# Attention phase: score-maximum PSUM buffers reshaped into four rooms over three banks, the row-constant transpose moved in with them, and the transpose and its copy rescheduled

A Trainium2 kernel in raw Bass, reviewed for correctness before it was run.

## The reference

~~~python
import numpy as np
import jax
import jax.numpy as jnp
def _softmax(x, axis=-1):
    return jax.nn.softmax(x, axis=axis)
def _gelu(x):
    return jax.nn.gelu(x, approximate=True)
def _silu(x):
    return jax.nn.silu(x)
def _sigmoid(x):
    return jax.nn.sigmoid(x)
def _layernorm(x, axis=-1, eps=1e-05):
    m = jnp.mean(x, axis=axis, keepdims=True)
    v = jnp.var(x, axis=axis, keepdims=True)
    return (x - m) / jnp.sqrt(v + eps)
def _scatter_add(tgt, idx, src, axis=0):
    return tgt.at[idx].add(src)
def _segment_sum(src, seg, n):
    return jax.ops.segment_sum(src, seg, n)
kernel_name = 'mk_prb_d1_jaxref_r4_d99979'
def setup_inputs(seed: int=0):
    np.random.seed(seed)
    _w = jnp.asarray
    def _L0_attn_setup():
        import math
        import jax, jax.numpy as jnp
        import numpy as np
        N_EMBD = 256
        N_HEAD = 16
        HEAD_DIM = N_EMBD // N_HEAD
        def alibi_slopes(n_heads):
            start = 2.0 ** (-2.0 ** (-(math.log2(n_heads) - 3)))
            return np.array([start * start ** i for i in range(n_heads)], dtype=np.float32)
        key = jax.random.key(seed)
        k1, k2, k3 = jax.random.split(key, 3)
        B, T, C = (2, 512, N_EMBD)
        x = jax.random.normal(k1, (B, T, C), dtype=jnp.float32)
        w_attn = jax.random.normal(k2, (3 * C, C), dtype=jnp.float32) * (1.0 / math.sqrt(C))
        w_proj = jax.random.normal(k3, (C, C), dtype=jnp.float32) * (1.0 / math.sqrt(C))
        return {'x': x, 'w_attn': w_attn, 'w_proj': w_proj}
    _L0_attn_in = _L0_attn_setup()
    def _L0_ffn_setup():
        import jax, jax.numpy as jnp
        import numpy as np
        K = 2
        CAP_FACTOR = 1.25
        key = jax.random.key(seed)
        ks = jax.random.split(key, 6)
        B, T, C, H, E = (8, 512, 256, 1024, 8)
        return {'x': jax.random.normal(ks[0], (B, T, C), dtype=jnp.float32), 'Wr': jax.random.normal(ks[1], (C, E), dtype=jnp.float32) * 0.02, 'W1': jax.random.normal(ks[2], (E, C, H), dtype=jnp.float32) * 0.02, 'b1': jax.random.normal(ks[3], (E, H), dtype=jnp.float32) * 0.02, 'W2': jax.random.normal(ks[4], (E, H, C), dtype=jnp.float32) * 0.02, 'b2': jax.random.normal(ks[5], (E, C), dtype=jnp.float32) * 0.02}
    _L0_ffn_in = _L0_ffn_setup()
    _d = {'L0_attn_x': _L0_attn_in['x'], 'L0_attn_w_attn': _L0_attn_in['w_attn'], 'L0_attn_w_proj': _L0_attn_in['w_proj'], 'L0_ffn_Wr': _L0_ffn_in['Wr'], 'L0_ffn_W1': _L0_ffn_in['W1'], 'L0_ffn_b1': _L0_ffn_in['b1'], 'L0_ffn_W2': _L0_ffn_in['W2'], 'L0_ffn_b2': _L0_ffn_in['b2']}
    _x0 = _d['L0_attn_x']
    _d['L0_attn_x'] = jax.random.normal(jax.random.fold_in(jax.random.key(seed), 1), (32, 512, 256), dtype=_x0.dtype)
    del _x0
    return _d
def reference(L0_attn_x, L0_attn_w_attn, L0_attn_w_proj, L0_ffn_Wr, L0_ffn_W1, L0_ffn_b1, L0_ffn_W2, L0_ffn_b2):
    def _L0_attn_ref(x, w_attn, w_proj):
        import math
        import jax, jax.numpy as jnp
        import numpy as np
        N_EMBD = 256
        N_HEAD = 16
        HEAD_DIM = N_EMBD // N_HEAD
        def alibi_slopes(n_heads):
            start = 2.0 ** (-2.0 ** (-(math.log2(n_heads) - 3)))
            return np.array([start * start ** i for i in range(n_heads)], dtype=np.float32)
        B, T, C = x.shape
        H, D = (N_HEAD, HEAD_DIM)
        qkv = x @ w_attn.T
        q, k, v = jnp.split(qkv, 3, axis=-1)
        q = q.reshape(B, T, H, D).transpose(0, 2, 1, 3)
        k = k.reshape(B, T, H, D).transpose(0, 2, 1, 3)
        v = v.reshape(B, T, H, D).transpose(0, 2, 1, 3)
        att = jnp.einsum('bhqd,bhkd->bhqk', q, k) * (1.0 / math.sqrt(D))
        pos = jnp.arange(T)
        rel = pos[None, :] - pos[:, None]
        slopes = jnp.asarray(alibi_slopes(H))[:, None, None]
        causal = rel <= 0
        bias = jnp.where(causal, slopes * rel, -jnp.inf)
        att = att + bias[None]
        att = jax.nn.softmax(att, axis=-1)
        y = jnp.einsum('bhqk,bhkd->bhqd', att, v)
        y = y.transpose(0, 2, 1, 3).reshape(B, T, C)
        return y @ w_proj.T
    def _L0_ffn_ref(x, Wr, W1, b1, W2, b2):
        import jax, jax.numpy as jnp
        import numpy as np
        K = 2
        CAP_FACTOR = 1.25
        B, T, C = x.shape
        E = Wr.shape[1]
        capacity = int(T / E * CAP_FACTOR)
        probs = jax.nn.softmax(x @ Wr, axis=-1)
        topk_probs, topk_experts = jax.lax.top_k(probs, K)
        S = T * K
        e_flat = topk_experts.reshape(B, S)
        p_flat = topk_probs.reshape(B, S)
        x_rep = jnp.repeat(x, K, axis=1)
        onehot = jax.nn.one_hot(e_flat, E, dtype=jnp.int32)
        pos_all = jnp.cumsum(onehot, axis=1) - onehot
        pos = jnp.take_along_axis(pos_all, e_flat[..., None], axis=-1)[..., 0]
        keep = pos < capacity
        pos_c = jnp.minimum(pos, capacity - 1)
        b_idx = jnp.broadcast_to(jnp.arange(B)[:, None], (B, S))
        buf = jnp.zeros((E, B, capacity, C), dtype=x.dtype)
        buf = buf.at[e_flat, b_idx, pos_c].add(x_rep * keep[..., None].astype(x.dtype))
        h = jax.nn.relu(jnp.einsum('ebnc,ech->ebnh', buf, W1) + b1[:, None, None, :])
        y = jnp.einsum('ebnh,ehc->ebnc', h, W2) + b2[:, None, None, :]
        y_tok = y[e_flat, b_idx, pos_c]
        y_tok = y_tok * keep[..., None].astype(x.dtype) * p_flat[..., None]
        out = y_tok.reshape(B, T, K, C).sum(axis=2)
        return out
    x = L0_attn_x
    xn = _layernorm(x, axis=-1)
    x = x + _L0_attn_ref(xn, L0_attn_w_attn, L0_attn_w_proj) + _L0_ffn_ref(xn, L0_ffn_Wr, L0_ffn_W1, L0_ffn_b1, L0_ffn_W2, L0_ffn_b2)
    return x
_drawn_inputs = setup_inputs
def setup_inputs(seed=0):
    import zlib
    import numpy as np
    out = dict(_drawn_inputs(seed))
    spreads = {}
    factors = {'L0_ffn_b1': 34.903, 'L0_ffn_b2': 8.0}
    for name, (base, spread) in spreads.items():
        noise = np.random.default_rng([zlib.crc32(name.encode()), seed]).standard_normal(out[name].shape)
        drawn = base * np.exp(spread * noise) if base else spread * noise
        out[name] = jnp.asarray(drawn.astype(out[name].dtype))
    for name, factor in factors.items():
        out[name] = (out[name] * factor).astype(out[name].dtype)
    return out
~~~

## The kernel before

This version passed the check below.

Parts that the change does not touch are left out, as marked.

~~~python
from contextlib import ExitStack
import concourse.bass as bass
from concourse import mybir
F32 = mybir.dt.float32
F16 = mybir.dt.float16
BF16 = mybir.dt.bfloat16
U32 = mybir.dt.uint32
U16 = mybir.dt.uint16
I32 = mybir.dt.int32
ALU = mybir.AluOpType
ACT = mybir.ActivationFunctionType
AX = mybir.AxisListType
RMAX = bass.bass_isa.ReduceOp.max
P = 128
T, C = 512, 256
NT = T // P
NC = C // P
NH, HD = 16, 16
E, HF = 8, 1024
CAP = int(T / E * 1.25)
NM = HF // P
GB = 4
GS = GB * CAP
H_BANKS = 2
SLOTS = E * CAP
EPS = 1e-5
X_SCALE = 1024.0
ALIBI_UP = 32.0
ROW_UP = 32768.0
HPG = 4
NG = NH // HPG
HALF = NH // 2
LEAD = 6
P_OFF = {0: 0, 1: 512, 3: 896, 2: 1024}
P_LEN = 1280
SCORE_UNITS = ((0,), (1, 3), (2,))
NU = len(SCORE_UNITS)
ROW_ALIBI, ROW_MAX = 64, 96
K_MAXIMA, K_SCORES = 96, 98
BIG = 2.0 ** 100
(M_A, M_P, M_R, V_A, V_P, V_R, A_POW, P_POW, R_POW, A_INV, SQ, QS, KS, S2, S_INV, QROW, Y_SC, ACC_DIV, ACC_SC,
 R_DIV, R_INV, M_1, M_2, M_B, V_1, V_2, V_B, W1_POW, W2_POW, H_POW, UP_DIV, UP_INV, UP_SC, DOWN_DIV, DOWN_SC,
 BOUND) = range(36)
def first_batch(b):
    return isinstance(b, int) and b == 0
def apart(eng):
    eng.nop(nofuse=True)
# ... lines 48 to 53 left out
def attention_phase(nc, top, x, waT, wpT, wr, c_mask, c_kbias, c_ident, c_ident32, c_maskT, xhl_dram, acc_dram,
                    qk_dram, logits, scales):
    NB = x.shape[0]
    x_v = x.rearrange("b (j p) c -> b p j c", p=P)
    with ExitStack() as ctx:
        def sb(name, shape, dt):
            return ctx.enter_context(nc.sbuf_tensor(name, shape, dt))
        def ps(name, shape, dt):
            return ctx.enter_context(nc.psum_tensor(name, shape, dt))
        def sem(name):
            return top.enter_context(nc.semaphore(name))
# ... lines 65 to 82 left out
        xhl = sb("xhl", [P, NT, 2, C], F16)
        xT = sb("xT", [P, 2, NC, T], F16)
        qk_rows = sb("qk_rows", [P, 2, 2, 2, T], F16)
        q_st = sb("q_st", [P, NH, T], F16)
        k_st = sb("k_st", [P, NH, T], F16)
        v_next = sb("v_next", [P, NT, C], F32)
        v_ones = sb("v_ones", [P, NT, NH, 2 * HD], F32)
        maxima = sb("maxima", [P, 2, HPG * NT], F32)
        c_hl = sb("c_hl", [P, 2, 2, HPG * NT], F16)
        c_rows = sb("c_rows", [2 * HPG * NT, 2, P], F16)
        probs = sb("probs", [P, 2, HPG, P_LEN], F32)
        y_sums = sb("y_sums", [P, T], F32)
        y_rec = sb("y_rec", [P, NT, HPG], F32)
        y_nrm = sb("y_nrm", [P, NT, C], F32)
        y_hl = sb("y_hl", [P, 2, NT, C], F16)
        yT = sb("yT", [P, 2, NC, T], F16)
        x_res = sb("x_res", [P, NT, C], F32)
        acc = sb("acc", [P, NT, C], F32)
        ps_max = ps("ps_max", [P, 2, T], F32)
        ps_st = ps("ps_st", [P, 2, T], F32)
        ps_y = ps("ps_y", [P, T], F32)
        ps_c = ps("ps_c", [P, T], F32)
        ps_m = ps("ps_m", [P, 2, T], F32)
        s_w = sem("s_w")
        s_amax = sem("s_amax")
        s_all = sem("s_all")
        s_sc = sem("s_sc")
        s_whi = sem("s_whi")
        s_fill = sem("s_fill")
        s_kb = sem("s_kb")
        with nc.Block() as block:
            @block.sync
            def _(sp):
                for dst, src in ((wa32[:], waT.rearrange("(c p) n -> p c n", p=P)),
                                 (wp32[:], wpT.rearrange("(c p) n -> p c n", p=P)),
                                 (wr32[:], wr.rearrange("(c p) n -> p c n", p=P)),
                                 (mask_q[:], c_mask), (ident[:], c_ident), (ident32[:], c_ident32), (mask_k[:].bitcast(U16), c_maskT[0]),
                                 (identb[:].bitcast(U16), c_maskT[1])):
                    sp.dma_start(dst, src).then_inc(s_w, 16)
                sp.wait_ge(s_fill, 3)
                sp.dma_start(k_st[ROW_ALIBI:ROW_ALIBI + 3, :, :], c_kbias).then_inc(s_kb, 16)
                sp.wait_ge(s_kb, 16)
                sp.wait_ge(s_w, 8 * 16)
            @block.vector
            def _(dve):
# ... lines 128 to 139 left out
                dve.wait_ge(s_sc, own.next())
                dve.tensor_scalar(sc(SQ), sc(A_POW), 2.0 ** 6, 1024.0, ALU.mult, ALU.min).then_inc(s_sc, 1)
                dve.wait_ge(s_sc, own.next())
                dve.tensor_scalar(sc(Y_SC), sc(A_POW), 2.0 ** 7, None, ALU.mult).then_inc(s_sc, 1)
# ... lines 144 to 153 left out
                dve.wait_ge(s_sc, own.next())
                for dst, src in ((ACC_SC, ACC_DIV), (R_INV, R_DIV), (A_INV, A_INV), (S_INV, S2)):
                    dve.reciprocal(sc(dst), sc(src)).then_inc(s_sc, 1)
                    dve.wait_ge(s_sc, own.next())
# ... lines 158 to 171 left out
                rows = slice(ROW_ALIBI, ROW_ALIBI + 3)
                dve.tensor_scalar(q_st[rows], q_st[rows], sc(QROW, ROW_ALIBI, ROW_ALIBI + 3), None,
                                  ALU.add).then_inc(s_sc, 1)
            @block.gpsimd
            def _(pool):
                pool.memset(q_st[:], 0.0).then_inc(s_fill, 1)
                pool.memset(k_st[:], 0.0).then_inc(s_fill, 1)
                pool.wait_ge(s_fill, 2)
                pool.memset(k_st[ROW_MAX:ROW_MAX + 2], ROW_UP).then_inc(s_fill, 1)
                pool.wait_ge(s_fill, 3)
                pool.memset(v_ones[:], 1.0).then_inc(s_fill, 1)
# ... lines 183 to 185 left out
            def _(act):
                act.wait_ge(s_sc, 17)
                act.activation(wa[:, 0], wa32[:], ACT.Copy, scale=sc(A_POW)).then_inc(s_whi, 1)
                act.activation(wp[:, 0], wp32[:], ACT.Copy, scale=sc(P_POW)).then_inc(s_whi, 1)
                for c in range(NC):
                    act.activation(wrs[:, c, 0, :], wr32[:, c, :], ACT.Copy, scale=sc(R_POW)).then_inc(s_whi, 1)
        x_landed = sem("x_landed")
        xs_made = sem("xs_made")
# ... lines 194 to 211 left out
        m_ready = sem("m_ready")
        m_done = sem("m_done")
        c_split = sem("c_split")
        c_turned = sem("c_turned")
        c_kept = sem("c_kept")
        c_in = [sem(f"c_in{g}") for g in range(NG)]
        st_ready = sem("st_ready")
        exp_done = sem("exp_done")
        pv_ready = sem("pv_ready")
        y_kept = sem("y_kept")
# ... lines 222 to 232 left out
        UNITS = NH * NT
        STU = NH * NU
        ROOT_STEPS = 16
        def run_turns(eng, turn):
# ... lines 237 to 239 left out
            turn(NB - 2, norm=False)
            turn(NB - 1, norm=False, front=False)
        def ahead(i, h, front):
            if h + LEAD < NH:
                return i, h + LEAD
            return (i + 1, h + LEAD - NH) if front else None
        with nc.Block() as block:
            @block.sync
            def _(sp):
# ... lines 249 to 265 left out
                def stack_qk(b, g):
                    if not first_batch(b):
                        sp.wait_ge(st_ready, STU * (b - 1) + (g + 1) * HPG * NU)
                        apart(sp)
                    sp.wait_ge(qk_stored[g // 2], 64 * (b + 1))
                    heads = slice(g % 2 * HPG, (g % 2 + 1) * HPG)
                    for qk, stack in ((0, q_st), (1, k_st)):
                        rows = qk_dram[b, g // 2, qk].rearrange("n (d h) t -> (n d) h t", h=HALF)
                        sp.dma_start(stack[0:3 * HD, g * HPG:(g + 1) * HPG, :], rows[:, heads, :]
                                     ).then_inc(qk_stacked[g], 16)
                def rows_c(b, g):
                    sp.wait_ge(c_kept, 4 * b + g + 1)
                    for part in range(2):
                        n = HPG * NT
                        sp.dma_start(q_st[ROW_MAX + part:ROW_MAX + part + 1, g * HPG:(g + 1) * HPG, :]
                                     .rearrange("o h (t q) -> o (h t) q", q=P),
                                     c_rows[part * n:(part + 1) * n, g % 2, :]).then_inc(c_in[g], 16)
                def load_res(b):
                    if not first_batch(b):
                        sp.wait_ge(p_kept, 2 * b)
                    sp.dma_start(x_res[:], x_v[b]).then_inc(xr_landed, 16)
                def store_acc(b):
                    for n in range(2):
                        sp.wait_ge(p_kept, 2 * b + n + 1)
                        sp.dma_start(acc_dram[b, :, 2 * n:2 * n + 2], acc[:, 2 * n:2 * n + 2]).then_inc(acc_stored, 16)
                def turn(i, first=False, norm=True, front=True):
                    if not first:
                        stack_qk(i, 3)
                    if front:
                        store_xhl(i + 1)
                    if norm:
# ... lines 297 to 299 left out
                    rows_c(i, 1)
                    if front:
                        store_q(i + 1, 0)
                        store_k(i + 1, 0)
                        stack_qk(i + 1, 0)
                    rows_c(i, 2)
                    if front:
                        store_q(i + 1, 1)
                        store_k(i + 1, 1)
                        stack_qk(i + 1, 1)
                    rows_c(i, 3)
                    if not first:
                        store_acc(i - 1)
                    if front:
                        stack_qk(i + 1, 2)
                        rows_c(i + 1, 0)
# ... lines 316 to 330 left out
            def _(pool):
# ... lines 332 to 364 left out
                def place_v(b):
# ... lines 366 to 369 left out
                    pool.tensor_copy(v_ones[:, :, :, 0:HD], v_next[:].rearrange("p j (h d) -> p j h d", d=HD)
                                     ).then_inc(v_placed, 1)
                def turn(i, first=False, norm=True, front=True):
                    place_v(i)
                    if not first:
# ... lines 375 to 384 left out
            def _(dve):
                LN_STEPS = 2 * NT + 2
# ... lines 387 to 416 left out
                def keep_xt(b):
                    dve.wait_ge(t_ready, 2 * b + 2)
                    dve.tensor_copy(xT[:, 1], ps_m[:, 1, :].bitcast(F16).rearrange("p (c t) -> p c t", c=NC)
                                    ).then_inc(xt_lo, 1)
                def keep_logits(b):
                    dve.wait_ge(r_ready, b + 1)
                    dve.tensor_reduce(logits[:, b], ps_m[:, 0, 0:NT * 2 * E].rearrange("p (j l e) -> p j e l", j=NT, l=2),
                                      AX.X, ALU.add).then_inc(r_kept, 1)
                def low_qk(b, n):
                    h, qk = n // 2, n % 2
                    dve.wait_ge(qk_hi, 4 * b + n + 1)
                    dve.scalar_tensor_tensor(qk_rows[:, h, qk, 1, :], ps_m[:, 1 - qk, :], sc(KS if qk else QS),
                                             qk_rows[:, h, qk, 0, :], ALU.mult, ALU.subtract).then_inc(qk_lo, 1)
                def maximum(b, h, qt):
                    g, j = h // HPG, h % HPG
                    dve.wait_ge(m_ready, UNITS * b + h * NT + qt + 1)
                    apart(dve)
                    n = (qt + 1) * P
                    dve.tensor_tensor_reduce(out=ps_max[:, qt % 2, 0:n], in0=ps_max[:, qt % 2, 0:n],
                                             in1=mask_q[:, T - n:T], scale=1.0, scalar=-3e38, op0=ALU.add, op1=ALU.max,
                                             accum_out=maxima[:, g % 2, j * NT + qt:j * NT + qt + 1]
                                             ).then_inc(m_done, 1)
                def negate(b, g):
                    dve.wait_ge(m_done, UNITS * b + (g + 1) * HPG * NT)
                    if g >= 2 or not first_batch(b):
                        dve.wait_ge(c_turned, 4 * b + g - 1)
                    dve.tensor_scalar(c_hl[:, g % 2, 0], maxima[:, g % 2], -1.0 / ROW_UP, None, ALU.mult
                                      ).then_inc(c_split, 1)
                    dve.wait_ge(c_split, 2 * (4 * b + g) + 1)
                    dve.scalar_tensor_tensor(c_hl[:, g % 2, 1], maxima[:, g % 2], -1.0 / ROW_UP, c_hl[:, g % 2, 0],
                                             ALU.mult, ALU.subtract).then_inc(c_split, 1)
                def normalise(b, g):
                    if g == 0 and not first_batch(b):
                        dve.wait_ge(y_split, 2 * b)
                    dve.wait_ge(y_turned, 4 * b + g + 1)
                    rows = ps_y[:].rearrange("p (t j s d) -> p t j s d", t=NT, j=HPG, s=2)
                    dve.reciprocal(y_rec[:], rows[:, :, :, 1, 0]).then_inc(y_rec_made, 1)
# ... lines 454 to 463 left out
                def add_input(b, n):
# ... lines 465 to 469 left out
                    dve.scalar_tensor_tensor(acc[:, 2 * n:2 * n + 2], ps_m[:, 1 - n, :].rearrange("p (j c) -> p j c", c=C),
                                             sc(ACC_SC), x_res[:, 2 * n:2 * n + 2], ALU.mult, ALU.add
                                             ).then_inc(p_kept, 1)
                def between(i, h, first, norm, front):
                    if front:
                        if h == 1:
                            keep_xt(i + 1)
# ... lines 477 to 489 left out
                    if norm:
# ... lines 491 to 494 left out
                        if h == 10:
                            scale_x(i + 2)
                def turn(i, first=False, norm=True, front=True):
                    for h in range(NH):
                        head = ahead(i, h, front)
                        for qt in range(NT):
                            if qt == 2:
                                between(i, h, first, norm, front)
                            if head:
                                maximum(*head, qt)
                        if head and head[1] % HPG == HPG - 1:
                            negate(head[0], head[1] // HPG)
                statistics(0)
                guess(0)
# ... lines 509 to 516 left out
                for h in range(LEAD):
                    for qt in range(NT):
                        maximum(0, h, qt)
                    if h == HPG - 1:
                        negate(0, 0)
# ... lines 522 to 527 left out
            def _(act):
                def keep_xt(b):
                    act.wait_ge(t_ready, 2 * b + 1)
                    act.activation(xT[:, 0], ps_m[:, 0, :].bitcast(F16).rearrange("p (c t) -> p c t", c=NC), ACT.Copy
                                   ).then_inc(xt_hi, 1)
                def keep_yt(b):
                    act.wait_ge(yt_ready, 2 * b + 1)
                    act.activation(yT[:, 0], ps_m[:, 0, :].bitcast(F16).rearrange("p (c t) -> p c t", c=NC), ACT.Copy
                                   ).then_inc(yt_hi, 1)
                def high_qk(b, n):
                    h, qk = n // 2, n % 2
                    act.wait_ge(qk_ready, 4 * b + n + 1)
                    if not first_batch(b):
                        act.wait_ge(qk_stored[h], 64 * b)
                    act.activation(qk_rows[:, h, qk, 0, :], ps_m[:, 1 - qk, :], ACT.Copy, scale=sc(KS if qk else QS)
                                   ).then_inc(qk_hi, 1)
                def keep_v(b, n):
                    act.wait_ge(v_ready, 2 * b + n + 1)
                    if not first_batch(b):
                        act.wait_ge(v_placed, b)
                    act.activation(v_next[:, 2 * n:2 * n + 2], ps_m[:, 1 - n, :].rearrange("p (j c) -> p j c", c=C),
                                   ACT.Copy, scale=sc(A_INV)).then_inc(v_kept, 1)
                def keep_c(b, g):
                    act.wait_ge(c_turned, 4 * b + g + 1)
                    if g >= 2:
                        act.wait_ge(c_in[g - 2], 32 * (b + 1))
                    elif not first_batch(b):
                        act.wait_ge(c_in[g + 2], 32 * b)
                    act.activation(c_rows[:, g % 2, :], ps_c[0:2 * HPG * NT, 0:P // 2].bitcast(F16), ACT.Copy
                                   ).then_inc(c_kept, 1)
                def exps(b, h):
                    g, j = h // HPG, h % HPG
                    if j == 0 and (g >= 2 or not first_batch(b)):
                        act.wait_ge(pv_ready, 4 * b + g - 1)
                    for u in range(NU):
                        n = h * NU + u
                        act.wait_ge(st_ready, STU * b + n + 1)
                        size = min(T, P_LEN - u * T)
                        act.activation(probs[:, g % 2, j, u * T:u * T + size], ps_st[:, n % 2, 0:size], ACT.Exp,
                                       scale=sc(S_INV)).then_inc(exp_done, 1)
                def keep_y(b, g):
                    act.wait_ge(pv_ready, 4 * b + g + 1)
                    if g or not first_batch(b):
                        act.wait_ge(y_turned, 4 * b + g)
                    act.activation(y_sums[:], ps_y[:], ACT.Copy).then_inc(y_kept, 1)
                def turn(i, first=False, norm=True, front=True):
                    for h in range(NH):
                        head = ahead(i, h - 1, front)
                        if head and head[1] % HPG == HPG - 1:
                            keep_c(head[0], head[1] // HPG)
                        exps(i, h)
                        if front:
                            if h == 0:
                                keep_xt(i + 1)
                            if h in (3, 4, 6, 7):
                                high_qk(i + 1, (3, 4, 6, 7).index(h))
                            if h in (14, 15):
                                keep_v(i + 1, h - 14)
                        if h == 1 and not first:
                            keep_y(i - 1, 3)
                        if h in (5, 10, 13):
                            keep_y(i, (5, 10, 13).index(h))
                        if h == 9 and not first:
                            keep_yt(i - 1)
                keep_xt(0)
                for n in range(4):
                    high_qk(0, n)
                for n in range(2):
                    keep_v(0, n)
                keep_c(0, 0)
                run_turns(act, turn)
                keep_y(NB - 1, 3)
                keep_yt(NB - 1)
            @block.tensor
            def _(pe):
# ... lines 603 to 618 left out
                def transpose_x(b, quarter):
                    if quarter == 0 and not first_batch(b):
                        pe.wait_ge(v_kept, 2 * b)
                    if quarter % 2 == 0:
# ... lines 623 to 638 left out
                def qk(b, n, quarter):
                    h, is_k = n // 2, n % 2
                    if quarter == 0 and n >= 2:
                        pe.wait_ge(qk_lo, 4 * b + n - 1)
                    if quarter == 0 and n == 1:
                        pe.wait_ge(r_kept, b + 1)
                    at = is_k * C + h * P
# ... lines 646 to 649 left out
                def values(b, n, quarter, first=False):
# ... lines 651 to 657 left out
                    if quarter == 3:
                        last.then_inc(v_ready, 1)
                def transpose_y(b, front, quarter):
                    if quarter == 0:
                        if front:
                            pe.wait_ge(qk_lo, 4 * (b + 2) + 4)
                        elif b == NB - 1:
                            pe.wait_ge(p_kept, 2 * b)
                        else:
                            pe.wait_ge(v_kept, 2 * (b + 2))
                    if quarter % 2 == 0:
                        pe.wait_ge(y_split, 2 * b + quarter // 2 + 1)
                    last = transpose_rows(lambda part: y_hl[:, part], quarter)
                    if quarter % 2 == 1:
                        last.then_inc(yt_ready, 1)
                def project(b, n, quarter):
                    if quarter == 0:
                        pe.wait_ge(yt_hi, b + 1)
                        pe.wait_ge(yt_lo, b + 1)
                    last = row_products(ps_m[:, 1 - n], lambda l, c, j: yT[:, l, c, (2 * n + j) * P:(2 * n + j + 1) * P],
                                        lambda r, c: wp[:, r, c, :], quarter)
                    if quarter == 3:
                        last.then_inc(p_ready, 1)
                def score_maxima(b, h, qt):
                    u = h * NT + qt
                    if u % (HPG * NT) == 0:
                        pe.wait_ge(qk_stacked[h // HPG], 32 * (b + 1))
                    if u >= 2 or not first_batch(b):
                        pe.wait_ge(m_done, UNITS * b + u - 1)
                    n = (qt + 1) * P
                    pe.matmul(ps_max[:, qt % 2, 0:n], q_st[0:K_MAXIMA, h, qt * P:n], k_st[0:K_MAXIMA, h, 0:n],
                              start=True, stop=True).then_inc(m_ready, 1)
                def turn_c(b, g):
                    pe.wait_ge(c_split, 2 * (4 * b + g) + 2)
                    if g >= 1 or not first_batch(b):
                        pe.wait_ge(c_kept, 4 * b + g)
                    pe.transpose(ps_c[0:2 * HPG * NT, 0:P // 2].bitcast(F16),
                                 c_hl[:, g % 2].rearrange("p l n -> p (l n)"), ident[:]).then_inc(c_turned, 1)
                def scores(b, h, u):
                    n = h * NU + u
                    if n % (HPG * NU) == 0:
                        pe.wait_ge(c_in[h // HPG], 32 * (b + 1))
                    if n >= 2 or not first_batch(b):
                        pe.wait_ge(exp_done, STU * b + n - 1)
                    for kt in SCORE_UNITS[u]:
                        at, size = P_OFF[kt] - u * T, T - kt * P
                        pe.matmul(ps_st[:, n % 2, at:at + size], k_st[0:K_SCORES, h, kt * P:(kt + 1) * P],
                                  q_st[0:K_SCORES, h, kt * P:T], start=True, stop=False, skip_group_check=True)
                        last = pe.matmul(ps_st[:, n % 2, at:at + P], identb[:], mask_k[:], start=False, stop=True,
                                         skip_group_check=True)
                    last.then_inc(st_ready, 1)
                def weighted_sums(b, g, quarter):
                    if quarter == 0:
                        pe.wait_ge(exp_done, STU * b + (g + 1) * HPG * NU)
                        if g == 0:
                            pe.wait_ge(v_placed, b + 1)
                        if g >= 1 or not first_batch(b):
                            pe.wait_ge(y_normed, 4 * b + g)
                    kt = quarter
                    for j in range(HPG):
                        last = pe.matmul(ps_y[32 * j:32 * j + 32, kt * P:T], v_ones[:, kt, g * HPG + j, :],
                                         probs[:, g % 2, j, P_OFF[kt]:P_OFF[kt] + T - kt * P],
                                         start=(kt == 0), stop=(kt == NT - 1), skip_group_check=True)
                    if quarter == 3:
                        last.then_inc(pv_ready, 1)
                def turn_y(b, g, quarter):
# ... lines 724 to 727 left out
                    if quarter == 3:
                        last.then_inc(y_turned, 1)
                def between(i, h, quarter, first, front):
                    if front:
                        if h == 0:
                            transpose_x(i + 1, quarter)
# ... lines 734 to 739 left out
                    if not first:
                        if h == 1:
                            weighted_sums(i - 1, 3, quarter)
                        if h == 2:
                            turn_y(i - 1, 3, quarter)
                        if h == 9:
                            transpose_y(i - 1, front, quarter)
                        if h in (11, 12):
                            project(i - 1, h - 11, quarter)
                    if h in (5, 10, 13):
                        weighted_sums(i, (5, 10, 13).index(h), quarter)
                    if h in (6, 11, 14):
                        turn_y(i, (6, 11, 14).index(h), quarter)
                def turn(i, first=False, norm=True, front=True):
                    for h in range(NH):
                        head, head_before = ahead(i, h, front), ahead(i, h - 1, front)
                        for qt in range(NT):
                            if head:
                                score_maxima(*head, qt)
                            if qt == 0 and head_before and head_before[1] % HPG == HPG - 1:
                                turn_c(head_before[0], head_before[1] // HPG)
                            if qt < NU:
                                scores(i, h, qt)
                            between(i, h, qt, first, front)
                for quarter in range(4):
                    transpose_x(0, quarter)
                for quarter in range(4):
                    router(0, quarter)
                for n in range(4):
                    for quarter in range(4):
                        qk(0, n, quarter)
                for n in range(2):
                    for quarter in range(4):
                        values(0, n, quarter, first=True)
                for h in range(LEAD):
                    for qt in range(NT):
                        score_maxima(0, h, qt)
                    if h == HPG:
                        turn_c(0, 0)
# ... lines 779 to 788 left out
def routing_phase(nc, top, w1, b1T, w2, b2, c_tri, c_erank, c_erow, c_brow, logits, scales, pos_slot, weight, row_of,
                  w1s, w2s, b1s, b2b):
    NB = logits.shape[1]
    N = NB * NT
    with ExitStack() as ctx:
        def sb(name, shape, dt):
            return ctx.enter_context(nc.sbuf_tensor(name, shape, dt))
        def sem(name):
            return top.enter_context(nc.semaphore(name))
# ... lines 798 to 800 left out
        RING = 4
# ... lines 802 to 814 left out
        ps_pos = ctx.enter_context(nc.psum_tensor("ps_pos", [P, N * E], F32))
# ... lines 816 to 829 left out
        with nc.Block() as block:
# ... lines 831 to 859 left out
            def _(act):
                act.wait_ge(s_route, 1)
                act.activation(t1[:], t0[:], ACT.Exp, scale=sc(R_INV)).then_inc(s_exp, 1)
                act.wait_ge(s_pow, 1)
                for e in range(E):
                    act.activation(w1s[:, 0, :, e, :], stage[:, e].rearrange("p (c h) -> p c h", c=NC), ACT.Copy,
                                   scale=sc(W1_POW)).then_inc(s_hi, 1)
                act.wait_ge(s_c, 6 * 16)
                act.activation(b1s[:], b1s[:], ACT.Copy, scale=sc(H_POW)).then_inc(s_b1, 1)
                act.wait_ge(s_pow, 2)
                for e in range(E):
                    act.wait_ge(s_w2[e % RING], 16 * ((E + e) // RING + 1))
                    if e == 0:
                        act.wait_ge(s_lo, E)
                    act.activation(w2s[:, 0, :, e, :], ring[:, e % RING].rearrange("p (k n) -> p k n", k=NM), ACT.Copy,
                                   scale=sc(W2_POW)).then_inc(s_hi, 1)
            @block.tensor
            def _(pe):
# ... lines 878 to 881 left out
                for at in range(0, N * E, 512):
                    to = min(at + 512, N * E)
                    pe.matmul(ps_pos[:, at:to], tri[:, 0], flat_taken[:, at:to], start=True, stop=False)
                    last = pe.matmul(ps_pos[:, at:to], tri[:, 1], flat_before[:, at:to], start=False, stop=True)
                last.then_inc(s_pos, 1)
            @block.vector
            def _(dve):
# ... lines 889 to 964 left out
                dve.wait_ge(s_own, own.next())
                ps = pos_slot[:].rearrange("p b j e -> p (b j) e")
                lgf = logits.rearrange("p b j e -> p (b j) e")
                dve.scalar_tensor_tensor(lgf, t0[:], 1.0, t1[:], ALU.add, ALU.mult).then_inc(s_own, 1)
                dve.wait_ge(s_own, own.next())
                dve.tensor_scalar(ps, lgf, -1.0, None, ALU.add).then_inc(s_own, 1)
                own.next()
                dve.tensor_scalar(t0[:], t0[:], float(CAP - 1), None, ALU.min).then_inc(s_own, 1)
                dve.wait_ge(s_own, own.next())
                dve.tensor_tensor(t0[:], t0[:], row(erow[:]), ALU.add).then_inc(s_own, 1)
# ... lines 975 to 1015 left out
def expert_phase(nc, top, c_iota, xhl_dram, acc_dram, y_dram, out, scales, spare, pos_slot, weight,
                 row_of, w1s, w2s, b1s, b2b):
    NB = pos_slot.shape[1]
    NQ = NB // GB
    assert NQ % 2 == 0
    out_v = out.rearrange("b (j p) c -> b p j c", p=P)
    TILES = ((0, P), (P, 2 * P), (2 * P, GS))
    NTI = len(TILES)
    MH = NM // 2
    with ExitStack() as ctx:
        def sb(name, shape, dt):
            return ctx.enter_context(nc.sbuf_tensor(name, shape, dt))
        def ps(name, shape, dt):
            return ctx.enter_context(nc.psum_tensor(name, shape, dt))
        def sem(name):
            return top.enter_context(nc.semaphore(name))
# ... lines 1032 to 1042 left out
        acc = spare[:, 0:NT * C].rearrange("p (j c) -> p j c", c=C)
        ps_x = ps("ps_x", [P, 2, 512], F32)
        ps_h = ps("ps_h", [P, H_BANKS, 512], F32)
        ps_o = ps("ps_o", [P, 3, 512], F32)
        b_const = sem("b_const")
        xg_landed = [sem(f"xg_landed{n}") for n in range(2)]
# ... lines 1049 to 1065 left out
        with nc.Block() as block:
            @block.sync
            def _(sp):
                def load_x(q, bb):
                    n = 4 * q + bb
                    if bb >= 2 or not first_batch(q):
                        sp.wait_ge(d_ready, 8 * (n - 1))
                    sp.dma_start(xg[:, bb % 2], xhl_dram[n]).then_inc(xg_landed[bb % 2], 16)
                def load_acc(q, bb):
                    n = 4 * q + bb
                    if bb or not first_batch(q):
                        sp.wait_ge(out_stored, 16 * n)
                    sp.dma_start(acc, acc_dram[n]).then_inc(acc_landed, 16)
                def store_y(q, odd, e):
                    if e == 0 and not first_batch(q):
                        sp.wait_ge(o_stored, NTI * E * 16 * q)
                    for t, (lo, hi) in enumerate(TILES):
# ... lines 1083 to 1088 left out
                def turn(q, odd, first=False, last=False):
# ... lines 1090 to 1096 left out
                    for e in range(1, E):
                        store_y(q, odd, e - 1)
                        if not first and e % 2 == 0:
                            store_out(q - 1, e // 2 - 1)
                            load_acc(q - 1, e // 2)
# ... lines 1102 to 1119 left out
            def _(pool):
                def high_h(q, e):
                    for n in range(NM // 2):
                        k = NM // 2 * (E * q + e) + n
                        if n % 2 == 0 and (e or not first_batch(q)):
                            if n == 0:
                                pool.wait_ge(halves, E * q + e)
# ... lines 1127 to 1158 left out
            def _(act):
# ... lines 1160 to 1167 left out
                def hidden(q, e):
                    for m in range(NM):
# ... lines 1170 to 1173 left out
                        act.activation(relu[:, m % 4], ps_h[:, (NM * e + m) % H_BANKS, 0:GS], ACT.Relu,
                                       bias=b1s[:, e, m:m + 1], scale=sc(UP_SC)).then_inc(relued, 1)
                def turn(q, odd, first=False, last=False):
                    for bb in range(GB):
# ... lines 1178 to 1327 left out
def program(nc, x, waT, wpT, wr, w1, b1T, w2, b2, c_mask, c_kbias, c_ident, c_ident32, c_maskT, c_tri, c_erank, c_erow, c_brow,
            c_iota, out):
    NB = x.shape[0]
    xhl_dram = nc.dram_tensor("xhl_scratch", [NB, P, NT, 2, C], F16, kind="Internal").ap()
    acc_dram = nc.dram_tensor("acc_scratch", [NB, P, NT, C], F32, kind="Internal").ap()
    qk_dram = nc.dram_tensor("qk_scratch", [NB, 2, 2, 3, P, T], F16, kind="Internal").ap()
    y_dram = [nc.dram_tensor(f"y_scratch{n}", [E * GS, C], F32, kind="Internal").ap() for n in range(2)]
    with ExitStack() as top:
        def lasting(name, shape, dt):
            return top.enter_context(nc.sbuf_tensor(name, shape, dt))
# ... lines 1338 to 1353 left out
def constants(nb):
# ... lines 1355 to 1369 left out
    return {
# ... lines 1371 to 1376 left out
        "c_erank": np.tile(np.arange(E, 0, -1, dtype=np.float32), (P, 1)),
        "c_erow": np.tile(np.arange(E, dtype=np.float32) * GS, (P, 1)),
        "c_brow": np.tile(np.array([b % GB * CAP for b in range(nb)], np.float32), (P, 1)),
        "c_iota": np.tile(np.arange(CAP, dtype=np.float16), (P, 1)),
# ... lines 1381 to 1385 left out
def kernel(L0_attn_x, L0_attn_w_attn, L0_attn_w_proj, L0_ffn_Wr, L0_ffn_W1, L0_ffn_b1, L0_ffn_W2, L0_ffn_b2):
# ... lines 1387 to 1402 left out
    aps = {name: nc.dram_tensor(name, a.shape, mybir.dt.from_np(a.dtype), kind="ExternalInput").ap()
           for name, a in arrays.items()}
    out = nc.dram_tensor("out", x.shape, mybir.dt.from_np(x.dtype), kind="ExternalOutput").ap()
# ... lines 1406 to 1409 left out
~~~

## The change

The score-maxima matmuls alternated between two PSUM banks, so TensorE could run only two query tiles ahead of VectorE. The four query tiles need 128, 256, 384 and 512 columns, so the change gives each tile its own room. It packs these rooms and the small transpose of the row constants into the three banks that `ps_max` and `ps_c` used together. TensorE may then run a whole head ahead. The transpose moves to the third quarter of a head and its ScalarE copy moves between two exponentials, so neither engine stalls on the negated maxima.

~~~diff
--- before.py
+++ after.py
@@ -97,13 +97,14 @@
         y_hl = sb("y_hl", [P, 2, NT, C], F16)
         yT = sb("yT", [P, 2, NC, T], F16)
         x_res = sb("x_res", [P, NT, C], F32)
         acc = sb("acc", [P, NT, C], F32)
-        ps_max = ps("ps_max", [P, 2, T], F32)
+        ps_max = ps("ps_max", [P, 3, T], F32)
         ps_st = ps("ps_st", [P, 2, T], F32)
         ps_y = ps("ps_y", [P, T], F32)
-        ps_c = ps("ps_c", [P, T], F32)
         ps_m = ps("ps_m", [P, 2, T], F32)
+        max_room = [ps_max[:, 0, 0:P], ps_max[:, 0, P:3 * P], ps_max[:, 1, P:4 * P], ps_max[:, 2, 0:T]]
+        c_room = ps_max[0:2 * HPG * NT, 1, 0:P // 2]
         s_w = sem("s_w")
         s_amax = sem("s_amax")
         s_all = sem("s_all")
         s_sc = sem("s_sc")
@@ -431,9 +432,9 @@
                     g, j = h // HPG, h % HPG
                     dve.wait_ge(m_ready, UNITS * b + h * NT + qt + 1)
                     apart(dve)
                     n = (qt + 1) * P
-                    dve.tensor_tensor_reduce(out=ps_max[:, qt % 2, 0:n], in0=ps_max[:, qt % 2, 0:n],
+                    dve.tensor_tensor_reduce(out=max_room[qt], in0=max_room[qt],
                                              in1=mask_q[:, T - n:T], scale=1.0, scalar=-3e38, op0=ALU.add, op1=ALU.max,
                                              accum_out=maxima[:, g % 2, j * NT + qt:j * NT + qt + 1]
                                              ).then_inc(m_done, 1)
                 def negate(b, g):
@@ -552,31 +553,31 @@
                     if g >= 2:
                         act.wait_ge(c_in[g - 2], 32 * (b + 1))
                     elif not first_batch(b):
                         act.wait_ge(c_in[g + 2], 32 * b)
-                    act.activation(c_rows[:, g % 2, :], ps_c[0:2 * HPG * NT, 0:P // 2].bitcast(F16), ACT.Copy
+                    act.activation(c_rows[:, g % 2, :], c_room.bitcast(F16), ACT.Copy
                                    ).then_inc(c_kept, 1)
-                def exps(b, h):
+                def exps(b, h, u):
                     g, j = h // HPG, h % HPG
-                    if j == 0 and (g >= 2 or not first_batch(b)):
+                    if j == 0 and u == 0 and (g >= 2 or not first_batch(b)):
                         act.wait_ge(pv_ready, 4 * b + g - 1)
-                    for u in range(NU):
-                        n = h * NU + u
-                        act.wait_ge(st_ready, STU * b + n + 1)
-                        size = min(T, P_LEN - u * T)
-                        act.activation(probs[:, g % 2, j, u * T:u * T + size], ps_st[:, n % 2, 0:size], ACT.Exp,
-                                       scale=sc(S_INV)).then_inc(exp_done, 1)
+                    n = h * NU + u
+                    act.wait_ge(st_ready, STU * b + n + 1)
+                    size = min(T, P_LEN - u * T)
+                    act.activation(probs[:, g % 2, j, u * T:u * T + size], ps_st[:, n % 2, 0:size], ACT.Exp,
+                                   scale=sc(S_INV)).then_inc(exp_done, 1)
                 def keep_y(b, g):
                     act.wait_ge(pv_ready, 4 * b + g + 1)
                     if g or not first_batch(b):
                         act.wait_ge(y_turned, 4 * b + g)
                     act.activation(y_sums[:], ps_y[:], ACT.Copy).then_inc(y_kept, 1)
                 def turn(i, first=False, norm=True, front=True):
                     for h in range(NH):
-                        head = ahead(i, h - 1, front)
-                        if head and head[1] % HPG == HPG - 1:
-                            keep_c(head[0], head[1] // HPG)
-                        exps(i, h)
+                        head_before = ahead(i, h - 1, front)
+                        for u in range(NU):
+                            exps(i, h, u)
+                            if u == 1 and head_before and head_before[1] % HPG == HPG - 1:
+                                keep_c(head_before[0], head_before[1] // HPG)
                         if front:
                             if h == 0:
                                 keep_xt(i + 1)
                             if h in (3, 4, 6, 7):
@@ -681,18 +682,18 @@
                 def score_maxima(b, h, qt):
                     u = h * NT + qt
                     if u % (HPG * NT) == 0:
                         pe.wait_ge(qk_stacked[h // HPG], 32 * (b + 1))
-                    if u >= 2 or not first_batch(b):
-                        pe.wait_ge(m_done, UNITS * b + u - 1)
+                    if u >= NT or not first_batch(b):
+                        pe.wait_ge(m_done, UNITS * b + u - NT + 1)
                     n = (qt + 1) * P
-                    pe.matmul(ps_max[:, qt % 2, 0:n], q_st[0:K_MAXIMA, h, qt * P:n], k_st[0:K_MAXIMA, h, 0:n],
+                    pe.matmul(max_room[qt], q_st[0:K_MAXIMA, h, qt * P:n], k_st[0:K_MAXIMA, h, 0:n],
                               start=True, stop=True).then_inc(m_ready, 1)
                 def turn_c(b, g):
                     pe.wait_ge(c_split, 2 * (4 * b + g) + 2)
                     if g >= 1 or not first_batch(b):
                         pe.wait_ge(c_kept, 4 * b + g)
-                    pe.transpose(ps_c[0:2 * HPG * NT, 0:P // 2].bitcast(F16),
+                    pe.transpose(c_room.bitcast(F16),
                                  c_hl[:, g % 2].rearrange("p l n -> p (l n)"), ident[:]).then_inc(c_turned, 1)
                 def scores(b, h, u):
                     n = h * NU + u
                     if n % (HPG * NU) == 0:
@@ -755,9 +756,9 @@
                         head, head_before = ahead(i, h, front), ahead(i, h - 1, front)
                         for qt in range(NT):
                             if head:
                                 score_maxima(*head, qt)
-                            if qt == 0 and head_before and head_before[1] % HPG == HPG - 1:
+                            if qt == 2 and head_before and head_before[1] % HPG == HPG - 1:
                                 turn_c(head_before[0], head_before[1] // HPG)
                             if qt < NU:
                                 scores(i, h, qt)
                             between(i, h, qt, first, front)
~~~

## The check

The check is the build for the chip, then a run in the instruction-level simulator with its race detector on. The run must end, and the outputs must be finite and agree with the reference within bounds. The ways it can end:

A. it passes
B. a data race: two accesses to the same memory (SBUF, PSUM or DRAM) that nothing orders, a PSUM bank conflict among them
C. a semaphore race: a wait that different increments can meet, or an increment or clear that is not ordered with a wait and can change what the wait sees
D. deadlock or hang: instructions wait on each other for ever, whether the build finds the cycle, the simulator stops, or the run times out
E. NaN or inf turns up in an output or on the way
F. wrong values: finite, but they differ from the reference by more than the check allows
G. a read of memory that was never written or still holds another tile's data, or an access out of bounds
H. the build refuses the kernel: no space, an operand or instruction that the hardware rules do not allow, or a check of the builder such as low-precision accumulation
I. the chip stops the program with an error

## The review, before the run

**PSUM space.** Before: 2 (`ps_max`) + 2 (`ps_st`) + 1 (`ps_y`) + 1 (`ps_c`) + 2 (`ps_m`) = 8 banks. After: 3 + 2 + 1 + 2 = 8. It fits.

**Shapes.** The rooms are 128, 256, 384 and 512 columns wide, which equals `n = (qt + 1) * P` for each tile. Each lies inside one bank. `c_room` is 32 partitions by 64 fp32 columns, or 128 as fp16, as before. It ends at column 64 of bank 1, and room 2 starts at column 128. No bytes overlap.

**Reuse of a room by its own tile.** The PE waits `m_done >= UNITS * b + u - NT + 1`, so unit u-4 has finished. That unit is the last user of the same room. This holds for `u < NT` in later batches too. It is correct by bytes.

**Sharing of banks (least trusted).** Rooms 0 and 1 are both in bank 0, over all 128 partitions.
- For head h, `score_maxima(b, h, 1)` has u = 4h+1 and waits only for m_done = 4(h-1)+2, which is tile 1 of the previous head.
- Nothing makes it wait for `maximum(b, h, 0)`, which reads and writes `max_room[0]` in the same bank.
- In the first head of batch 0, `u >= NT` is false and there is no `m_done` wait at all. The PE issues tiles 0, 1, 2 and 3 back to back, while VectorE starts on tile 0 as soon as `m_ready` is 1.
- So a 256-column PE write into bank 0 is unordered with a VectorE read and write of bank 0. The old code put tiles 0 and 1 in different banks and waited for u-2.

Bank 1 has the same trouble.
- In a turn the PE issues `score_maxima(*head, 2)` and then `turn_c`. `turn_c` waits for `c_split` and `c_kept`, and neither covers the maximum of the current head's tile 2.
- VectorE works on `max_room[2]` while the PE writes `c_room` in partitions 0–31 of that bank.
- `keep_c` on ScalarE then reads `c_room`, ordered only by `c_turned`. It can meet VectorE on room 2, or the next head's PE write there.

The Trainium skill's page on PSUM says that two engines in one bank and 32-partition quadrant at once collide even on disjoint columns, and that guards must go by bank. The shown code otherwise keeps to this. `ps_c` held a whole bank for 64 columns, and `keep_xt` splits ScalarE and VectorE over two `ps_m` banks.

**Written bits.** `start=True` for room 1 clears the bits of room 0 but not its data. Every maxima matmul is a closed group and nothing accumulates there. `scores` already has two starts in one bank before a read. Safe.

**Deadlock.**
- `turn_c` at `qt == 2` needs `negate` of the previous head, which VectorE reaches with maxima already issued.
- ScalarE blocks in `keep_c` after exponentials 0 and 1. The PE needs only work earlier than those before `turn_c`. `scores(i, h, 2)` needs exponential 0.
- The shown `between` steps at h = 2, 6, 10 and 14 depend on ScalarE work from earlier heads, such as `keep_y` at 1, 5 and 13.
- With `front=False`, `head` is None at h = 10, but the `turn_c` test uses only `head_before`. ScalarE uses the same test. No cycle found.

**Counts.** `exp_done` still rises three times a head, `c_kept` and `c_turned` once a group, and `m_done` once a unit. The `pv_ready` wait moved to `u == 0` and still comes before the first write of the `probs` half.

**Buffers `c_rows`, `c_hl`, `maxima`.** Their waits are unchanged and still cover reuse two groups later.

**Numerics.** The operands and arithmetic are the same. Uninitialised reads: each room is read only after a matmul of the same width.

The outcome depends on whether bank sharing is checked by bank. If only bytes count, the version should pass.

Chances: A 27%, B 64%, C 2%, D 3%, E 1%, F 1%, G 1%, H 1%, I 0%.

Forecast: B

## The result

The version failed with a data race.

~~~text
PsumBankConflict: PSUM bank conflict (core 0): DVE READ(ps_max) and the earlier PE WRITE(ps_max) both use PSUM bank 0, partitions 0-31, and nothing orders them: the earlier instruction is PE instruction #82 and engine DVE is only synchronized with PE instructions through #81. Two engines may not access one 2048-byte PSUM bank within the same 32-partition quadrant at the same time, reads included and whether or not their bytes overlap (here partitions 0-127 on PE and 0-127 on DVE): the bank is one single-ported RAM per partition and the hardware does not arbitrate. On trn2 the NEFF runs to completion and NRT reports TRAINIUM_NC_ERROR_TYPE_PSUM_COLLISION (NRT_EXEC_COMPLETED_WITH_ERR, code 1004), a colliding read can return corrupted data and a colliding Activation or DVE write is mostly dropped; measured for every pairing of a PE write, an Activation read or write and a DVE read or write in one block, clean across quadrants and across banks. Order the two with a semaphore wait, or put them on different banks. (neuron-cc's scheduler fences such pairs, in a pass concourse does not run; Tile serializes the accesses to each PSUM bank.)
Prior Instruction I-2888 :  PE Matmult out=[dt.float32@ps_max_set+128:[[1536, 128], [1, 256]]] in=[dt.float16@k_st_set:[[8192, 96], [1, 256]], dt.float16@q_st_set+128:[[8192, 96], [1, 128]]] start_tensor_calc=True stop_tensor_calc=True tile_size=(128, 128) tile_position=(0, 0)  update:S[m_ready]++1
Current Instruction I-819 : DVE TENSOR_TENSOR_REDUCE_ADD_MAX out=[dt.float32@ps_max_set:[[1536, 128], [1, 128]], dt.float32@maxima_set:[[32, 128], [1, 1]]] in=[dt.float32@ps_max_set:[[1536, 128], [1, 128]], dt.float32@mask_q_set+384:[[512, 128], [1, 128]], -300000000000000000000000000000000000000, 1] isa_opcode=174 verify=True op_name=TENSOR_TENSOR_REDUCE_ADD_MAX rd1_en=True subdim=0 shape=CustomDveShape.TTSS imm2=0.0 row=1 perf_max=0 stateful=False 
~~~

## The repair

A later version passed the same check. Against the failing version:

~~~diff
--- before.py
+++ after.py
@@ -92,24 +92,23 @@
         c_rows = sb("c_rows", [2 * HPG * NT, 2, P], F16)
         probs = sb("probs", [P, 2, HPG, P_LEN], F32)
         y_sums = sb("y_sums", [P, T], F32)
         y_rec = sb("y_rec", [P, NT, HPG], F32)
         y_nrm = sb("y_nrm", [P, NT, C], F32)
         y_hl = sb("y_hl", [P, 2, NT, C], F16)
         yT = sb("yT", [P, 2, NC, T], F16)
         x_res = sb("x_res", [P, NT, C], F32)
         acc = sb("acc", [P, NT, C], F32)
-        ps_max = ps("ps_max", [P, 3, T], F32)
+        ps_max = ps("ps_max", [P, 2, T], F32)
         ps_st = ps("ps_st", [P, 2, T], F32)
         ps_y = ps("ps_y", [P, T], F32)
+        ps_c = ps("ps_c", [P, T], F32)
         ps_m = ps("ps_m", [P, 2, T], F32)
-        max_room = [ps_max[:, 0, 0:P], ps_max[:, 0, P:3 * P], ps_max[:, 1, P:4 * P], ps_max[:, 2, 0:T]]
-        c_room = ps_max[0:2 * HPG * NT, 1, 0:P // 2]
         s_w = sem("s_w")
         s_amax = sem("s_amax")
         s_all = sem("s_all")
         s_sc = sem("s_sc")
         s_whi = sem("s_whi")
         s_fill = sem("s_fill")
         s_kb = sem("s_kb")
         with nc.Block() as block:
             @block.sync
@@ -427,19 +426,19 @@
                     h, qk = n // 2, n % 2
                     dve.wait_ge(qk_hi, 4 * b + n + 1)
                     dve.scalar_tensor_tensor(qk_rows[:, h, qk, 1, :], ps_m[:, 1 - qk, :], sc(KS if qk else QS),
                                              qk_rows[:, h, qk, 0, :], ALU.mult, ALU.subtract).then_inc(qk_lo, 1)
                 def maximum(b, h, qt):
                     g, j = h // HPG, h % HPG
                     dve.wait_ge(m_ready, UNITS * b + h * NT + qt + 1)
                     apart(dve)
                     n = (qt + 1) * P
-                    dve.tensor_tensor_reduce(out=max_room[qt], in0=max_room[qt],
+                    dve.tensor_tensor_reduce(out=ps_max[:, qt % 2, 0:n], in0=ps_max[:, qt % 2, 0:n],
                                              in1=mask_q[:, T - n:T], scale=1.0, scalar=-3e38, op0=ALU.add, op1=ALU.max,
                                              accum_out=maxima[:, g % 2, j * NT + qt:j * NT + qt + 1]
                                              ).then_inc(m_done, 1)
                 def negate(b, g):
                     dve.wait_ge(m_done, UNITS * b + (g + 1) * HPG * NT)
                     if g >= 2 or not first_batch(b):
                         dve.wait_ge(c_turned, 4 * b + g - 1)
                     dve.tensor_scalar(c_hl[:, g % 2, 0], maxima[:, g % 2], -1.0 / ROW_UP, None, ALU.mult
                                       ).then_inc(c_split, 1)
@@ -548,19 +547,19 @@
                         act.wait_ge(v_placed, b)
                     act.activation(v_next[:, 2 * n:2 * n + 2], ps_m[:, 1 - n, :].rearrange("p (j c) -> p j c", c=C),
                                    ACT.Copy, scale=sc(A_INV)).then_inc(v_kept, 1)
                 def keep_c(b, g):
                     act.wait_ge(c_turned, 4 * b + g + 1)
                     if g >= 2:
                         act.wait_ge(c_in[g - 2], 32 * (b + 1))
                     elif not first_batch(b):
                         act.wait_ge(c_in[g + 2], 32 * b)
-                    act.activation(c_rows[:, g % 2, :], c_room.bitcast(F16), ACT.Copy
+                    act.activation(c_rows[:, g % 2, :], ps_c[0:2 * HPG * NT, 0:P // 2].bitcast(F16), ACT.Copy
                                    ).then_inc(c_kept, 1)
                 def exps(b, h, u):
                     g, j = h // HPG, h % HPG
                     if j == 0 and u == 0 and (g >= 2 or not first_batch(b)):
                         act.wait_ge(pv_ready, 4 * b + g - 1)
                     n = h * NU + u
                     act.wait_ge(st_ready, STU * b + n + 1)
                     size = min(T, P_LEN - u * T)
                     act.activation(probs[:, g % 2, j, u * T:u * T + size], ps_st[:, n % 2, 0:size], ACT.Exp,
@@ -677,28 +676,28 @@
                         pe.wait_ge(yt_lo, b + 1)
                     last = row_products(ps_m[:, 1 - n], lambda l, c, j: yT[:, l, c, (2 * n + j) * P:(2 * n + j + 1) * P],
                                         lambda r, c: wp[:, r, c, :], quarter)
                     if quarter == 3:
                         last.then_inc(p_ready, 1)
                 def score_maxima(b, h, qt):
                     u = h * NT + qt
                     if u % (HPG * NT) == 0:
                         pe.wait_ge(qk_stacked[h // HPG], 32 * (b + 1))
-                    if u >= NT or not first_batch(b):
-                        pe.wait_ge(m_done, UNITS * b + u - NT + 1)
+                    if u >= 2 or not first_batch(b):
+                        pe.wait_ge(m_done, UNITS * b + u - 1)
                     n = (qt + 1) * P
-                    pe.matmul(max_room[qt], q_st[0:K_MAXIMA, h, qt * P:n], k_st[0:K_MAXIMA, h, 0:n],
+                    pe.matmul(ps_max[:, qt % 2, 0:n], q_st[0:K_MAXIMA, h, qt * P:n], k_st[0:K_MAXIMA, h, 0:n],
                               start=True, stop=True).then_inc(m_ready, 1)
                 def turn_c(b, g):
                     pe.wait_ge(c_split, 2 * (4 * b + g) + 2)
                     if g >= 1 or not first_batch(b):
                         pe.wait_ge(c_kept, 4 * b + g)
-                    pe.transpose(c_room.bitcast(F16),
+                    pe.transpose(ps_c[0:2 * HPG * NT, 0:P // 2].bitcast(F16),
                                  c_hl[:, g % 2].rearrange("p l n -> p (l n)"), ident[:]).then_inc(c_turned, 1)
                 def scores(b, h, u):
                     n = h * NU + u
                     if n % (HPG * NU) == 0:
                         pe.wait_ge(c_in[h // HPG], 32 * (b + 1))
                     if n >= 2 or not first_batch(b):
                         pe.wait_ge(exp_done, STU * b + n - 1)
                     for kt in SCORE_UNITS[u]:
                         at, size = P_OFF[kt] - u * T, T - kt * P
~~~

## Which parts matter

Each of these was run through the same check:

- only the part of the repair at lines 436 to 436 (from `dve.tensor_tensor_reduce(out=max_room[qt], in0=max_room[qt],`) of the failing version: failed with a data race, as before
- only the part of the repair at lines 686 to 689 (from `if u >= NT or not first_batch(b):`) of the failing version: read memory that it had not written, or went out of bounds ("RuntimeError: Attempt to read data for psum tensor ps_max (id: 1) accessed memory that's uninitialized")

## Why

**The fault.** The first of these two definitions puts the maxima of query tiles 0 and 1 into one PSUM bank:

`max_room = [ps_max[:, 0, 0:P], ps_max[:, 0, P:3 * P], ps_max[:, 1, P:4 * P], ps_max[:, 2, 0:T]]`

`c_room = ps_max[0:2 * HPG * NT, 1, 0:P // 2]`

Rooms 0 and 1 are columns 0–127 and 128–383 of bank 0. The new wait reaches only as far as each room's own previous use:

`if u >= NT or not first_batch(b):`
`pe.wait_ge(m_done, UNITS * b + u - NT + 1)`

In the first head of batch 0, u is 0 to 3, so TensorE does not wait for `m_done` at all.

**Order of events.** The operands identify the tiles.
- The PE write starts at `ps_max_set+128` with 256 columns. It reads `q_st_set+128` and `k_st_set` at offset 0, so it is head 0, tile 1.
- The DVE read starts at `ps_max_set` with 128 columns. Its mask is at +384 and its output goes to `maxima_set` at offset 0, so it is tile 0.
- TensorE writes room 0, raises `m_ready`, and goes on to room 1.
- VectorE needs only `m_ready` at 1 for tile 0. It is therefore synchronized through PE instruction #81, while #82 writes the same bank on the same partitions.

The offsets do not give the batch. A number as low as 82 fits the lead-in of batch 0, whose first head has no `m_done` wait.

**Later heads.** The `m_done` wait falls short there too.
- Tile 1 of head h has u = 4h+1 and waits for `m_done` = 4h−2. Tile 0 of the same head needs 4h+1.
- Tile 0 of head h waits for 4h−3. Tile 1 of head h−1 finishes at 4h−2.

**A second sharing, in bank 1.** Room 2 and `c_room` share that bank. `turn_c` follows the tile-2 matmul and waits only for `c_split` and `c_kept`. Its write is not ordered with VectorE's work on room 2. The run stopped before reporting any such pair.

**The repair.** It restores two banks for the maxima with `ps_max[:, qt % 2, 0:n]`, and restores the wait `UNITS * b + u - 1`. Adjacent tiles then lie in different banks, and unit u waits for unit u−2, the last user of its bank. Giving `ps_c` its own bank again removes the sharing in bank 1. This is a cure, because each bank's users are ordered by a semaphore. Its price is that TensorE can no longer run a whole head ahead.

**Runs of parts.**
- Line 436 alone still races. VectorE's tile 0 reads the same 128 columns and TensorE still writes room 1 beside them.
- Lines 686 to 689 alone give an uninitialised read. TensorE puts tile 1 into bank 1 while VectorE still reads `max_room[1]` in bank 0, whose columns 128–383 tile 1 no longer writes.

The matmul's destination and the reduction's operands must therefore change together. Restoring the wait alone while keeping the rooms would not help by the arithmetic: u−1 is 4h for tile 1, one short of tile 0 of the same head (not run).

**Unrelated.** The repair keeps the per-unit `exps(b, h, u)`, `keep_c` after `u == 1`, and `turn_c` at `qt == 2`. That version passes.

**Not settled.** No run restores only the `ps_c` lines, or only the maxima, so it is not shown that the checker would have reported the sharing in bank 1.

## On a chip

Yes, whenever the two accesses overlap in time. The Trainium skill's page on PSUM reports that two engines in one bank and quadrant collide even on disjoint columns. The run then ends with status 1004, reads may return wrong data and VectorE writes are mostly dropped, and the tool message says the same.

## The review in hindsight

The review was right, and it named the reported pair. The deciding step was to look past byte overlap: "Nothing makes it wait for `maximum(b, h, 0)`, which reads and writes `max_room[0]` in the same bank." It then noted that the first head of batch 0 has no `m_done` wait.

One claim was too broad. It said `keep_c` "can meet VectorE on room 2, or the next head's PE write there." Inside the turns the second half is false. If `keep_c` runs in step h of `turn`, then before the tile-2 maxima of step h+1 TensorE issues `scores(i, h + 1, 1)`, with n = 3h+4, which waits for `exp_done` at 3h+3 within the batch. That includes exponential 2 of head h, which ScalarE issues after `keep_c`. That half holds only in the lead-in, where `turn_c(0, 0)` is followed by the maxima of head 5 with no `scores` between.

The review also left out one crossing in bank 0: tile 0 of a head against tile 1 of the head before. It kept 27% for a pass in case only bytes counted, although the skill page it cited says that guards must go by bank and quadrant, not by address.

## What to carry to other kernels

When several small PSUM buffers are packed into one bank, recompute every wait per bank and 32-partition quadrant. A wait that protects a buffer's own reuse does not by itself order it with its neighbours in the bank. Check the first trip in particular, where reuse waits are often skipped altogether. Disjoint columns do not separate two engines.
